# Linear attention, feed-forward and window attention over eight batches

A Trainium2 kernel in raw Bass, and a series of changes to it. Each change is traced through the code, then its result is given.

The kernel passes eight batches of 1024 rows by 128 features through `linear_attention`, `feed_forward` and `window_attention`, with DRAM tensors between the stages. In each stage `turns` runs a software pipeline: `turn(k, s)` computes the middle of batch `k`, the tail (normalisation, residual, store) of batch `k - 1` and the head (load, normalisation, transpose) of batch `k + 1`. Buffers such as `x`, `xn` and `z` in `linear_attention` come in pairs indexed by `s` and `1 - s`. Inside a block each engine runs its own queue, and only semaphore counts order one engine against another; `clear` sets the semaphores back to zero between blocks. In `linear_attention` the loaded batch lands in `fresh`, from which the Vector engine normalises and GpSimd copies to `x` for the residual addition two turns later.

## The inputs

The reference program's inputs, by name, type and shape:

~~~text
L0_attn_inputs: float32 [8, 1024, 128]
L0_attn_W_Q: float32 [128, 1024]
L0_attn_W_K: float32 [128, 1024]
L0_attn_W_V: float32 [128, 1024]
L0_attn_W_fc: float32 [1024, 128]
L0_attn_gamma: float32 [128]
L0_attn_beta: float32 [128]
L0_ffn_w1_w: float32 [512, 128]
L0_ffn_w1_s: float32 [512]
L0_ffn_w2_w: float32 [512, 128]
L0_ffn_w2_s: float32 [512]
L0_ffn_h1_w: float32 [512, 512]
L0_ffn_h1_s: float32 [512]
L0_ffn_h2_w: float32 [512, 512]
L0_ffn_h2_s: float32 [512]
L0_ffn_w3_w: float32 [128, 512]
L0_ffn_w3_s: float32 [128]
L1_attn_Wqkv: float32 [384, 128]
L1_attn_bqkv: float32 [384]
L1_attn_Wgate: float32 [128, 128]
L1_attn_bgate: float32 [128]
L1_attn_Wout: float32 [128, 128]
L1_attn_bout: float32 [128]
L1_attn_pos_bias: float32 [68, 16]
L1_attn_offsets: int32 [68]
L1_ffn_w1_w: float32 [512, 128]
L1_ffn_w1_s: float32 [512]
L1_ffn_w2_w: float32 [512, 128]
L1_ffn_w2_s: float32 [512]
L1_ffn_h1_w: float32 [512, 512]
L1_ffn_h1_s: float32 [512]
L1_ffn_h2_w: float32 [512, 512]
L1_ffn_h2_s: float32 [512]
L1_ffn_w3_w: float32 [128, 512]
L1_ffn_w3_s: float32 [128]
~~~

## The kernel

This version passes the check below. Parts that the changes do not touch are left out, as marked.

~~~python
import numpy as np
from contextlib import ExitStack
import concourse.bass as bass
from concourse import mybir
F32 = mybir.dt.float32
F32R = mybir.dt.float32r
I32 = mybir.dt.int32
ALU = mybir.AluOpType
ACT = mybir.ActivationFunctionType
AX = mybir.AxisListType
P = 128
B, N, D = 8, 1024, 128
NT = N // P
CH = 512
NC = N // CH
H0, DK = 16, 64
NF = H0 * DK // P
HID = 512
NB = HID // P
H1, HD = 16, 8
NG, GH = 4, 4
NOFF = 68
REACH = 192
WIN = P + REACH
TAB = P + WIN
EPS = 1e-5
DEN_EPS = 1e-8
FAR = 1e30
def f32(ap):
    return ap.bitcast(F32)
class Norm:
    def __init__(self, nc, sb, sem, tag):
# ... lines 33 to 40 left out
        self.rstd_ready = sem(f"{tag}_rstd_ready")
    def statistics(self, src, tiles=range(NT)):
        for t in tiles:
            self.nc.vector.bn_stats(self.stats[:, t, :], src[:, t, 0:D]).then_inc(self.stats_done, 1)
    def moments(self, dve):
        dve.wait_ge(self.stats_done, NT)
        for t in range(NT):
            self.nc.vector.bn_aggr(self.mean_var[:, t, :], self.stats[:, t, :]).then_inc(self.moments_done, 1)
    def root(self, pool, minus_half):
        pool.wait_ge(self.moments_done, NT)
        self.nc.gpsimd.tensor_scalar(self.var_eps[:, :], self.mean_var[:, :, 1], EPS, None,
                                     ALU.add).then_inc(self.eps_added, 1)
        pool.wait_ge(self.eps_added, 1)
        self.nc.gpsimd.tensor_tensor(self.rstd[:, :], self.var_eps[:, :], minus_half,
                                     ALU.pow).then_inc(self.rstd_ready, 1)
    def apply(self, dve, out, src, done, tiles=range(NT)):
        dve.wait_ge(self.moments_done, NT)
        dve.wait_ge(self.rstd_ready, 1)
        for t in tiles:
            self.nc.vector.tensor_scalar(out[:, t, 0:D], src[:, t, 0:D], self.mean_var[:, t, 0:1],
                                         self.rstd[:, t:t + 1], ALU.subtract, ALU.mult).then_inc(done, 1)
def turns(nc, sems, turn, head, tail):
    head()
    clear(nc, sems)
    turn(0, 0, has_tail=False)
    clear(nc, sems)
    with nc.Fori(0, B // 2 - 1) as i:
        for s in (1, 0):
            turn(i * 2 + (2 - s), s)
            clear(nc, sems)
    turn(B - 1, 1, has_head=False)
    clear(nc, sems)
    tail()
    clear(nc, sems)
def rows(ap, k):
    return ap[k].rearrange("(t p) d -> p t d", p=P)
def split(nc, eng, hi, lo, x, done, base):
# ... lines 78 to 80 left out
def clear(nc, sems):
    with nc.Block() as block:
        @block.sync
        def _(sp):
            for s in sems:
                sp.sem_clear(s)
def linear_attention(nc, x_in, x_out, W_Q, W_K, W_VT, W_fc, gamma, beta, c_ident, c_headcol, c_headsel):
    with ExitStack() as ctx:
        def sb(name, shape, dt=F32):
            return ctx.enter_context(nc.sbuf_tensor("la_" + name, shape, dt))
        sems = []
        def sem(name):
            s = ctx.enter_context(nc.semaphore("la_" + name))
            sems.append(s)
            return s
        ps = ctx.enter_context(nc.psum_tensor("la_ps", [P, 8, CH], F32))
        ident = sb("ident", [P, P])
        wq_hi, wq_lo = sb("wq_hi", [P, H0 * DK], F32R), sb("wq_lo", [P, H0 * DK], F32R)
        wk_hi, wk_lo = sb("wk_hi", [P, H0 * DK], F32R), sb("wk_lo", [P, H0 * DK], F32R)
        wvt, wfc = sb("wvt", [P, NF, D]), sb("wfc", [P, NF, D])
        wvfc = sb("wvfc", [P, H0, D])
        headcol = sb("headcol", [P, NF, 32])
        headsel = sb("headsel", [P, NF, P], F32R)
        gamma_b, beta_b = sb("gamma_b", [P, D]), sb("beta_b", [P, D])
        minus_half = sb("minus_half", [P, NT])
        x = [sb(f"x{i}", [P, NT, D]) for i in range(2)]
        fresh = sb("fresh", [P, NT, D])
        xn = [sb(f"xn{i}", [P, NT, D + 1]) for i in range(2)]
        xt_hi = [sb(f"xt_hi{i}", [P, N], F32R) for i in range(2)]
        xt_lo = [sb(f"xt_lo{i}", [P, N], F32R) for i in range(2)]
        z = [sb(f"z{i}", [P, NT, D]) for i in range(2)]
        kn = sb("kn", [P, 2, H0 * DK])
        kx = sb("kx", [P, NF, D + 1])
        ksum_col = sb("ksum_col", [P, NF, 32])
        kxt = sb("kxt", [P, NF, P])
        m = sb("m", [P, NF, D])
        q = sb("q", [P, NF, N])
        den = [sb(f"den{c}", [P, P]) for c in range(NC)]
        rden = [sb(f"rden{c}", [P, P]) for c in range(NC)]
        rden_hi, rden_lo = sb("rden_hi", [P, NC, 4, P], F32R), sb("rden_lo", [P, NC, 4, P], F32R)
        norm_in = Norm(nc, sb, sem, "norm_in")
        norm_sum = Norm(nc, sb, sem, "norm_sum")
        norm_out = Norm(nc, sb, sem, "norm_out")
        w_in = sem("w_in")
        w_ready = sem("w_ready")
        wvfc_mm = sem("wvfc_mm")
        x_loaded = sem("x_loaded")
        xn_ready = sem("xn_ready")
        xt_mm = sem("xt_mm")
        xt_hi_ready = sem("xt_hi_ready")
# ... lines 131 to 146 left out
        qd_ready = sem("qd_ready")
        out_mm = sem("out_mm")
        z_normed = sem("z_normed")
        affine = sem("affine")
        y_ready = sem("y_ready")
        stored = sem("stored")
        with nc.Block() as block:
            @block.sync
            def _(sp):
                sp.dma_start(q[:, 0, :], W_Q).then_inc(w_in, 16)
                sp.dma_start(q[:, 1, :], W_K).then_inc(w_in, 16)
                sp.dma_start(wvt[:, :, :], W_VT.rearrange("(f p) d -> p f d", p=P)).then_inc(w_in, 16)
                sp.dma_start(wfc[:, :, :], W_fc.rearrange("(f p) d -> p f d", p=P)).then_inc(w_in, 16)
                sp.dma_start(ident[:, :], c_ident).then_inc(w_in, 16)
                sp.dma_start(headcol[:, :, :], c_headcol.rearrange("p (f c) -> p f c", f=NF)).then_inc(w_in, 16)
                sp.dma_start(q[:, 2, :], c_headsel).then_inc(w_in, 16)
                sp.dma_start(gamma_b[:, :], gamma.rearrange("(a d) -> a d", a=1).broadcast_to([P, D])).then_inc(w_in, 16)
                sp.dma_start(beta_b[:, :], beta.rearrange("(a d) -> a d", a=1).broadcast_to([P, D])).then_inc(w_in, 16)
            @block.gpsimd
            def _(pool):
                nc.gpsimd.memset(minus_half[:, :], -0.5)
                for i in range(2):
                    nc.gpsimd.memset(xn[i][:, :, D:D + 1], 1.0)
            @block.vector
            def _(dve):
                nc.vector.memset(rden_hi[:, :, :, :].bitcast(F32), 0.0)
                nc.vector.memset(rden_lo[:, :, :, :].bitcast(F32), 0.0)
                dve.wait_ge(w_in, 9 * 16)
                split(nc, dve, wq_hi[:, :], wq_lo[:, :], q[:, 0, :], w_ready, 0)
                split(nc, dve, wk_hi[:, :], wk_lo[:, :], q[:, 1, :], w_ready, 2)
                nc.vector.tensor_copy(headsel[:, :, :].rearrange("p f c -> p (f c)"), q[:, 2, :])
                for n in range(H0 // 4):
                    dve.wait_ge(wvfc_mm, n + 1)
                    nc.vector.tensor_copy(wvfc[:, 4 * n:4 * n + 4, :].rearrange("p h d -> p (h d)"), ps[:, n, :])
            @block.tensor
            def _(pe):
                pe.wait_ge(w_in, 9 * 16)
                for n in range(H0):
                    s, f = n // NF, n % NF
                    mm = pe.matmul(ps[:, n // 4, (n % 4) * D:(n % 4 + 1) * D], wvt[64 * s:64 * s + 64, f, :],
                                   wfc[64 * s:64 * s + 64, f, :], start=True, stop=True)
                    if n % 4 == 3:
                        mm.then_inc(wvfc_mm, 1)
        clear(nc, sems)
        def head_dve(dve, s):
            dve.wait_ge(x_loaded, 16)
            norm_in.statistics(fresh)
            norm_in.moments(dve)
            norm_in.apply(dve, xn[s], fresh, xn_ready)
        def head_pe(pe, s, bank):
            for t in range(NT):
                pe.wait_ge(xn_ready, t + 1)
                pe.transpose(ps[:, bank + t // 4, (t % 4) * P:(t % 4 + 1) * P], xn[s][:, t, 0:D],
                             ident[:, :]).then_inc(xt_mm, 1)
        def head_act(act, s, bank):
            for c in range(NC):
                act.wait_ge(xt_mm, 4 * (c + 1))
                nc.scalar.copy(xt_hi[s][:, c * CH:(c + 1) * CH], ps[:, bank + c, :]).then_inc(xt_hi_ready, 1)
        def head_lower(dve, s, bank):
            for c in range(NC):
                dve.wait_ge(xt_hi_ready, c + 1)
                nc.vector.tensor_tensor(xt_lo[s][:, c * CH:(c + 1) * CH], ps[:, bank + c, :],
                                        f32(xt_hi[s][:, c * CH:(c + 1) * CH]), ALU.subtract).then_inc(xt_ready, 1)
        def tail_dve(dve, s):
            norm_sum.statistics(z[s])
            norm_sum.moments(dve)
            norm_sum.apply(dve, z[s], z[s], z_normed)
            dve.wait_ge(z_normed, NT)
            nc.vector.tensor_tensor(z[s][:, :, :], z[s][:, :, :],
                                    gamma_b[:, None, :].broadcast_to([P, NT, D]), ALU.mult).then_inc(affine, 1)
            dve.wait_ge(affine, 1)
            nc.vector.tensor_tensor(z[s][:, :, :], z[s][:, :, :],
                                    beta_b[:, None, :].broadcast_to([P, NT, D]), ALU.add).then_inc(affine, 1)
            dve.wait_ge(affine, 2)
            norm_out.statistics(z[s])
            norm_out.moments(dve)
            norm_out.apply(dve, z[s], z[s], z_normed)
            dve.wait_ge(z_normed, 2 * NT)
            nc.vector.tensor_tensor(z[s][:, :, :], x[s][:, :, :], z[s][:, :, :], ALU.add).then_inc(y_ready, 1)
        def tail_pool(pool):
            norm_sum.root(pool, minus_half[:, :])
            norm_out.root(pool, minus_half[:, :])
        def tail_store(sp, k, s):
            sp.wait_ge(y_ready, 1)
            sp.dma_start(rows(x_out, k), z[s][:, :, :]).then_inc(stored, 16)
        def head():
            with nc.Block() as block:
                @block.sync
                def _(sp):
                    sp.dma_start(fresh[:, :, :], rows(x_in, 0)).then_inc(x_loaded, 16)
                @block.gpsimd
                def _(pool):
                    norm_in.root(pool, minus_half[:, :])
                    pool.wait_ge(x_loaded, 16)
                    nc.gpsimd.tensor_copy(x[0][:, :, :], fresh[:, :, :])
                @block.scalar
                def _(act):
                    head_act(act, 0, 6)
                @block.vector
                def _(dve):
                    head_dve(dve, 0)
                    head_lower(dve, 0, 6)
                @block.tensor
                def _(pe):
                    head_pe(pe, 0, 6)
        def tail():
            with nc.Block() as block:
                @block.sync
                def _(sp):
                    tail_store(sp, B - 1, 1)
                    sp.wait_ge(stored, 16)
                @block.gpsimd
                def _(pool):
                    tail_pool(pool)
                @block.vector
                def _(dve):
                    tail_dve(dve, 1)
        def turn(k, s, has_head=True, has_tail=True):
            with nc.Block() as block:
                @block.sync
                def _(sp):
                    if has_head:
                        sp.dma_start(fresh[:, :, :], rows(x_in, k + 1)).then_inc(x_loaded, 16)
                    if has_tail:
                        tail_store(sp, k - 1, 1 - s)
                        sp.wait_ge(stored, 16)
                @block.gpsimd
                def _(pool):
                    if has_tail:
                        tail_pool(pool)
                    if has_head:
                        norm_in.root(pool, minus_half[:, :])
                        if has_tail:
                            pool.wait_ge(y_ready, 1)
                        pool.wait_ge(x_loaded, 16)
                        nc.gpsimd.tensor_copy(x[1 - s][:, :, :], fresh[:, :, :])
                @block.scalar
                def _(act):
                    for t in range(NT):
                        for c in range(2):
                            n = 2 * t + c
                            act.wait_ge(k_mm, n + 1)
                            if t >= 2 and c == 0:
                                act.wait_ge(kx_mm, t - 1)
                            nc.scalar.activation(kn[:, t % 2, c * CH:(c + 1) * CH], ps[:, n % 4, :],
                                                 ACT.Sigmoid).then_inc(k_ready, 1)
                    for n in range(NF * NC):
                        c, f = n // NF, n % NF
                        act.wait_ge(q_mm, n + 1)
                        nc.scalar.activation(q[:, f, c * CH:(c + 1) * CH], ps[:, n % 4, :],
                                             ACT.Sigmoid).then_inc(q_ready, 1)
                        if n == 5:
                            for i in range(2):
                                act.wait_ge(kxt_mm, 4 * (i + 1))
                                nc.scalar.copy(kxt[:, 4 * i:4 * i + 4, :].rearrange("p f d -> p (f d)"),
                                               ps[:, 6 + i, :]).then_inc(kxt_ready, 1)
                        if n == 9:
                            for i in range(2):
                                act.wait_ge(m_mm, 4 * (i + 1))
                                nc.scalar.copy(m[:, 4 * i:4 * i + 4, :].rearrange("p f d -> p (f d)"),
                                               ps[:, 6 + i, :]).then_inc(m_ready, 1)
                    if has_head:
                        head_act(act, 1 - s, 6)
                @block.vector
                def _(dve):
                    if has_tail:
                        tail_dve(dve, 1 - s)
                    if has_head:
                        head_dve(dve, 1 - s)
                    dve.wait_ge(kx_mm, NT)
                    for f in range(NF // 2):
                        nc.vector.tensor_copy(kx[:, 2 * f:2 * f + 2, :],
                                              ps[:, 4 + f, 0:2 * (D + 1)].rearrange("p (a d) -> p a d", a=2)
                                              ).then_inc(kx_copied, 1)
                    dve.wait_ge(kx_copied, NF // 2)
                    nc.vector.tensor_tensor(ksum_col[:, :, :], headcol[:, :, :],
                                            kx[:, :, D:D + 1].broadcast_to([P, NF, 32]), ALU.mult).then_inc(ksum_ready, 1)
                    def invert(c):
                        dve.wait_ge(den_mm, c + 1)
                        nc.vector.tensor_scalar(den[c][:, :], ps[:, 4 + c, 0:P], DEN_EPS, None,
                                                ALU.add).then_inc(den_step, 1)
                        dve.wait_ge(den_step, 6 * c + 1)
                        nc.vector.reciprocal(rden[c][:, :], den[c][:, :]).then_inc(den_step, 1)
                        dve.wait_ge(den_step, 6 * c + 2)
                        for g in range(4):
                            nc.vector.tensor_copy(rden_hi[32 * g:32 * g + 32, c, g, :],
                                                  rden[c][32 * g:32 * g + 32, :]).then_inc(den_step, 1)
                        dve.wait_ge(den_step, 6 * c + 6)
                        for g in range(4):
                            nc.vector.tensor_tensor(rden_lo[32 * g:32 * g + 32, c, g, :], rden[c][32 * g:32 * g + 32, :],
                                                    f32(rden_hi[32 * g:32 * g + 32, c, g, :]),
                                                    ALU.subtract).then_inc(rden_ready, 1)
                    invert(0)
                    for n in range(NF * NC):
                        c, f = n // NF, n % NF
                        dve.wait_ge(spread_mm, n + 1)
                        cols = slice(c * CH, (c + 1) * CH)
                        nc.vector.tensor_tensor(q[:, f, cols], q[:, f, cols], ps[:, n % 4, :],
                                                ALU.mult).then_inc(qd_ready, 1)
                        if n == 3:
                            invert(1)
                        if n == NF - 1 and has_head:
                            head_lower(dve, 1 - s, 6)
                    for c in range(NC):
                        dve.wait_ge(out_mm, 4 * (c + 1))
                        nc.vector.tensor_tensor(z[s][:, 4 * c:4 * c + 4, :],
                                                ps[:, 6 + c, :].rearrange("p (t d) -> p t d", t=4),
                                                xn[s][:, 4 * c:4 * c + 4, 0:D], ALU.add)
                @block.tensor
                def _(pe):
                    def three(out, lhs, rhs):
                        pe.matmul(out, lhs[0], rhs[0], start=True, stop=False)
                        pe.matmul(out, lhs[0], rhs[1], start=False, stop=False)
                        return pe.matmul(out, lhs[1], rhs[0], start=False, stop=True)
                    def k_times_x(t):
                        pe.wait_ge(k_ready, 2 * t + 2)
                        for f in range(NF):
                            mm = pe.matmul(ps[:, 4 + f // 2, (f % 2) * (D + 1):(f % 2 + 1) * (D + 1)],
                                           kn[:, t % 2, f * P:(f + 1) * P], xn[s][:, t, :],
                                           start=(t == 0 and f % 2 == 0), stop=(t == NT - 1), skip_group_check=True)
                        mm.then_inc(kx_mm, 1)
                    for t in range(NT):
                        toks = slice(t * P, (t + 1) * P)
# ... lines 370 to 384 left out
                    def times_wvfc():
                        pe.wait_ge(kxt_ready, 2)
                        for f in range(NF):
                            for h in range(2):
                                mm = pe.matmul(ps[64 * h:64 * h + 64, 6 + f // 4, (f % 4) * P:(f % 4 + 1) * P],
                                               kxt[:, f, 64 * h:64 * h + 64], wvfc[:, NF * h + f, :],
                                               start=True, stop=True)
                            mm.then_inc(m_mm, 1)
                    def den_of(n):
                        c, f = n // NF, n % NF
                        pe.wait_ge(q_ready, n + 1)
                        pe.wait_ge(ksum_ready, 1)
                        for g in range(4):
                            mm = pe.matmul(ps[32 * g:32 * g + 32, 4 + c, 0:P], ksum_col[:, f, :],
                                           q[:, f, c * CH + P * g:c * CH + P * (g + 1)],
                                           start=(f == 0), stop=(f == NF - 1))
                        if f == NF - 1:
                            mm.then_inc(den_mm, 1)
                    LAG = 4
                    for n in range(NF * NC):
# ... lines 405 to 414 left out
                        if n == 7:
                            times_wvfc()
                        if n >= LAG:
                            den_of(n - LAG)
                    for n in range(NF * NC - LAG, NF * NC):
                        den_of(n)
                    def spread(n):
                        c, f = n // NF, n % NF
                        if n >= 4:
                            pe.wait_ge(qd_ready, n - 3)
                        else:
                            pe.wait_ge(q_ready, NF * NC - 3 + n)
                        pe.wait_ge(rden_ready, 4 * (c + 1))
                        pe.matmul(ps[:, n % 4, :], headsel[:, f, :],
                                  rden_hi[:, c, :, :].rearrange("p a n -> p (a n)"), start=True, stop=False)
                        pe.matmul(ps[:, n % 4, :], headsel[:, f, :],
                                  rden_lo[:, c, :, :].rearrange("p a n -> p (a n)"),
                                  start=False, stop=True).then_inc(spread_mm, 1)
                    def out_of(t):
                        c = t // 4
                        pe.wait_ge(qd_ready, NF * (c + 1))
                        if has_head:
                            pe.wait_ge(xt_ready, c + 1)
                        for f in range(NF):
                            mm = pe.matmul(ps[:, 6 + c, (t % 4) * D:(t % 4 + 1) * D], q[:, f, t * P:(t + 1) * P],
                                           m[:, f, :], start=(f == 0), stop=(f == NF - 1))
                        mm.then_inc(out_mm, 1)
                    for n in range(4):
                        spread(n)
                    pe.wait_ge(m_ready, 2)
                    if has_head:
                        head_pe(pe, 1 - s, 6)
                    for n in range(4, NF + 4):
                        spread(n)
                    for t in range(4):
                        out_of(t)
                        spread(NF + 4 + t)
                    for t in range(4, NT):
                        out_of(t)
        turns(nc, sems, turn, head, tail)
def feed_forward(nc, tag, x_in, x_out, w1t, w1s, w2t, w2s, h1t, h1s, h2t, h2s, w3t, w3s, c_ident):
    with ExitStack() as ctx:
        def sb(name, shape, dt=F32):
            return ctx.enter_context(nc.sbuf_tensor(tag + name, shape, dt))
        sems = []
        def sem(name):
            s = ctx.enter_context(nc.semaphore(tag + name))
            sems.append(s)
            return s
        ps = ctx.enter_context(nc.psum_tensor(tag + "ps", [P, 8, CH], F32))
        ident = sb("ident", [P, P])
        w1, w2 = sb("w1", [P, HID], F32R), sb("w2", [P, HID], F32R)
        h1, h2 = sb("h1", [P, NB, HID], F32R), sb("h2", [P, NB, HID], F32R)
        w3 = sb("w3", [P, NB, D], F32R)
        raw = sb("raw", [P, 2 * HID + 2 * NB * HID + NB * D])
        s1, s2, s3, s4 = (sb(f"s{i}", [P, NB]) for i in range(4))
        s5 = sb("s5", [P, D])
        minus_half = sb("minus_half", [P, NT])
        x = [sb(f"x{i}", [P, NT, D]) for i in range(2)]
        fresh = sb("fresh", [P, NT, D])
        xn = sb("xn", [P, NT, D])
        xt_hi = [sb(f"xt_hi{i}", [P, N], F32R) for i in range(2)]
        xt_lo = [sb(f"xt_lo{i}", [P, N], F32R) for i in range(2)]
# ... lines 478 to 481 left out
        full = sb("full", [P, 3, CH])
        norm_in = Norm(nc, sb, sem, "norm_in")
        norm_out = Norm(nc, sb, sem, "norm_out")
        w_in = sem("w_in")
        x_loaded = sem("x_loaded")
        xn_ready = sem("xn_ready")
        xt_mm = sem("xt_mm")
        xt_hi_ready = sem("xt_hi_ready")
# ... lines 490 to 498 left out
        gelu_lo = sem("gelu_lo")
        out_mm = sem("out_mm")
        late_out_mm = sem("late_out_mm")
        late_z_ready = sem("late_z_ready")
        z_normed = sem("z_normed")
        y_ready = sem("y_ready")
        stored = sem("stored")
        o1, o2 = 2 * HID, 2 * HID + NB * HID
        o3 = o2 + NB * HID
        with nc.Block() as block:
            @block.sync
            def _(sp):
                sp.dma_start(raw[:, 0:HID], w1t).then_inc(w_in, 16)
                sp.dma_start(raw[:, HID:o1], w2t).then_inc(w_in, 16)
                sp.dma_start(raw[:, o1:o2].rearrange("p (k o) -> p k o", k=NB),
                             h1t.rearrange("(k p) o -> p k o", p=P)).then_inc(w_in, 16)
                sp.dma_start(raw[:, o2:o3].rearrange("p (k o) -> p k o", k=NB),
                             h2t.rearrange("(k p) o -> p k o", p=P)).then_inc(w_in, 16)
                sp.dma_start(raw[:, o3:].rearrange("p (k o) -> p k o", k=NB),
                             w3t.rearrange("(k p) o -> p k o", p=P)).then_inc(w_in, 16)
                for s, src in ((s1, w1s), (s2, w2s), (s3, h1s), (s4, h2s)):
                    sp.dma_start(s[:, :], src).then_inc(w_in, 16)
                sp.dma_start(s5[:, :], w3s.rearrange("(a d) -> a d", a=1).broadcast_to([P, D])).then_inc(w_in, 16)
                sp.dma_start(ident[:, :], c_ident).then_inc(w_in, 16)
            @block.gpsimd
            def _(pool):
                nc.gpsimd.memset(minus_half[:, :], -0.5)
            @block.vector
            def _(dve):
                dve.wait_ge(w_in, 11 * 16)
                nc.vector.tensor_copy(w1[:, :], raw[:, 0:HID])
                nc.vector.tensor_copy(w2[:, :], raw[:, HID:o1])
                nc.vector.tensor_copy(h1[:, :, :].rearrange("p k o -> p (k o)"), raw[:, o1:o2])
                nc.vector.tensor_copy(h2[:, :, :].rearrange("p k o -> p (k o)"), raw[:, o2:o3])
                nc.vector.tensor_copy(w3[:, :, :].rearrange("p k o -> p (k o)"), raw[:, o3:])
        clear(nc, sems)
        SRC = ((None, 0, 2), (None, 1, 0))
        DST = ((0, 2, 1), (1, 0, 2))
        TR = 6
        def bank_of(n):
            return 6 + n if n < 2 else (n - 2) % 6
        LAST_UP = (6, 7, 5)
        def head_pe(pe, s):
            for t in range(NT):
                pe.wait_ge(xn_ready, t + 1)
                pe.transpose(ps[:, TR + t // 4, (t % 4) * P:(t % 4 + 1) * P], xn[:, t, :],
                             ident[:, :]).then_inc(xt_mm, 1)
        def head_act(act, s, c):
            act.wait_ge(xt_mm, 4 * (c + 1))
            nc.scalar.copy(xt_hi[s][:, c * CH:(c + 1) * CH], ps[:, TR + c, :]).then_inc(xt_hi_ready, 1)
        def head_lower(dve, s, c):
            dve.wait_ge(xt_hi_ready, c + 1)
            nc.vector.tensor_tensor(xt_lo[s][:, c * CH:(c + 1) * CH], ps[:, TR + c, :],
                                    f32(xt_hi[s][:, c * CH:(c + 1) * CH]), ALU.subtract).then_inc(xt_ready, 1)
        first, second = range(NT // 2), range(NT // 2, NT)
        def tail_step(dve, s, i):
            if i == 0:
                norm_out.statistics(z[s], first)
            elif i == 1:
                norm_out.statistics(z[s], second)
# ... lines 559 to 564 left out
            elif i == 5:
                dve.wait_ge(z_normed, NT)
                nc.vector.tensor_tensor(z[s][:, :, :], x[s][:, :, :], z[s][:, :, :], ALU.add).then_inc(y_ready, 1)
        def head_step(dve, s, i):
            if i == 0:
                dve.wait_ge(x_loaded, 16)
                norm_in.statistics(fresh, first)
            elif i == 1:
# ... lines 573 to 577 left out
            elif i == 4:
                norm_in.apply(dve, xn, fresh, xn_ready, second)
        def out_of(pe, c, t, done):
            src, toks = DST[c][2], slice(t * P, (t + 1) * P)
            for k_ in range(NB):
                pe.matmul(ps[:, TR + c, t * D:(t + 1) * D], hid_hi[src][:, k_, toks],
                          w3[:, k_, :], start=(k_ == 0), stop=False)
                mm = pe.matmul(ps[:, TR + c, t * D:(t + 1) * D], hid_lo[src][:, k_, toks],
                               w3[:, k_, :], start=False, stop=(k_ == NB - 1))
            mm.then_inc(done, 1)
        def z_of(dve, s, c, done):
            dve.wait_ge(done, 4)
# ... lines 590 to 594 left out
        def tail_store(sp, k, s):
            sp.wait_ge(y_ready, 1)
            sp.dma_start(rows(x_out, k), z[s][:, :, :]).then_inc(stored, 16)
        def head():
            with nc.Block() as block:
                @block.sync
                def _(sp):
                    sp.dma_start(fresh[:, :, :], rows(x_in, 0)).then_inc(x_loaded, 16)
                @block.gpsimd
                def _(pool):
                    norm_in.root(pool, minus_half[:, :])
                    pool.wait_ge(x_loaded, 16)
                    nc.gpsimd.tensor_copy(x[0][:, :, :], fresh[:, :, :])
                @block.scalar
                def _(act):
                    for c in range(NC):
                        head_act(act, 0, c)
                @block.vector
                def _(dve):
                    for i in range(5):
                        head_step(dve, 0, i)
                    for c in range(NC):
                        head_lower(dve, 0, c)
                @block.tensor
                def _(pe):
                    head_pe(pe, 0)
        def tail():
            with nc.Block() as block:
                @block.sync
                def _(sp):
                    tail_store(sp, B - 1, 1)
                    sp.wait_ge(stored, 16)
                @block.gpsimd
                def _(pool):
                    norm_out.root(pool, minus_half[:, :])
                @block.vector
                def _(dve):
                    late_z(dve, 1)
                    dve.wait_ge(late_z_ready, 1)
                    for i in range(6):
                        tail_step(dve, 1, i)
                @block.tensor
                def _(pe):
                    for t in range(4):
                        out_of(pe, 1, t, late_out_mm)
        def turn(k, s, has_head=True, has_tail=True):
            with nc.Block() as block:
                @block.sync
                def _(sp):
                    if has_head:
                        sp.dma_start(fresh[:, :, :], rows(x_in, k + 1)).then_inc(x_loaded, 16)
                    if has_tail:
                        tail_store(sp, k - 1, 1 - s)
                        sp.wait_ge(stored, 16)
                @block.gpsimd
                def _(pool):
                    if has_head:
                        norm_in.root(pool, minus_half[:, :])
                    if has_tail:
                        norm_out.root(pool, minus_half[:, :])
                        pool.wait_ge(y_ready, 1)
                    if has_head:
                        pool.wait_ge(x_loaded, 16)
                        nc.gpsimd.tensor_copy(x[1 - s][:, :, :], fresh[:, :, :])
                @block.scalar
# ... lines 660 to 723 left out
                def _(pe):
# ... lines 725 to 736 left out
                    for n in range(2 * NB * NC):
# ... lines 738 to 751 left out
                        for k_ in range(NB):
                            pe.matmul(ps[:, bank_of(n), :], w[:, k_, o * P:(o + 1) * P], hid_hi[src][:, k_, :],
                                      start=(k_ == 0), stop=False)
                            mm = pe.matmul(ps[:, bank_of(n), :], w[:, k_, o * P:(o + 1) * P], hid_lo[src][:, k_, :],
                                           start=False, stop=(k_ == NB - 1))
                        mm.then_inc(hid_mm, 1)
                        if has_head and n == 5:
                            head_pe(pe, 1 - s)
# ... lines 760 to 765 left out
def window_attention(nc, x_in, x_out, WqkvT, bqkv, WgateT, bgate, WoutT, bout, pos_bias, offsets,
                     c_ident, c_dist, c_ones_rows, c_turned, table, parts):
    with ExitStack() as ctx:
        def sb(name, shape, dt=F32):
            return ctx.enter_context(nc.sbuf_tensor("wa_" + name, shape, dt))
        sems = []
        def sem(name):
            s = ctx.enter_context(nc.semaphore("wa_" + name))
            sems.append(s)
            return s
        ps = ctx.enter_context(nc.psum_tensor("wa_ps", [P, 8, CH], F32))
        BY_VECTOR = (2, 2, 2, 4)
# ... lines 778 to 867 left out
        with nc.Block() as block:
# ... lines 869 to 894 left out
            def _(pool):
                nc.gpsimd.memset(minus_half[:, :], -0.5)
                nc.gpsimd.memset(ones[:, :], 1.0).then_inc(w_ready, 1)
                nc.gpsimd.memset(vp[:, :, :, :], 0.0).then_inc(w_ready, 1)
                pool.wait_ge(w_ready, 2)
                nc.gpsimd.memset(vp[:, :, :, HD:HD + 1], 1.0)
                nc.gpsimd.memset(negtop[:, :, :], 0.0)
# ... lines 902 to 932 left out
            def _(pe):
                pe.wait_ge(w_ready, 1)
                pe.wait_ge(hit_ready, 3)
                for n in range(2):
                    cols = slice(n * TAB, (n + 1) * TAB)
                    pe.matmul(ps[0:H1, n, 0:TAB], pos[:, :], hit[:, cols], start=True, stop=True)
                    pe.matmul(ps[0:H1, 2 + n, 0:TAB], ones[:, :], hit[:, cols], start=True, stop=True).then_inc(table_mm, 1)
                pe.wait_ge(table_in, 3 * 16)
                for n in range(2 * H1):
                    h = n % H1
                    if n < H1:
                        src = bias_qk[:, h, :]
                    elif h < 3 * GH:
                        src = prob[:, h * WIN:(h + 1) * WIN]
                    else:
                        src = junk[:, h - 3 * GH, :]
                    if n >= 4:
                        pe.wait_ge(flip_copied, 2 * (n - 3))
                    pe.matmul(ps[:, 4 + n % 4, 0:WIN], turned, src, start=True, stop=True).then_inc(flip_mm, 1)
        clear(nc, sems)
        QP = (0, 0, 1)
        KP = (0, 1, 0)
        TOPS, PROBS = 0, 1
# ... lines 956 to 972 left out
        TR = 6
        def head_norm(dve, s, stored_before):
            dve.wait_ge(x_loaded, 16)
            norm_in.statistics(x[s])
            norm_in.moments(dve)
# ... lines 978 to 980 left out
        def head_pe(pe):
            for t in range(NT):
                pe.wait_ge(xn_ready, t + 1)
                pe.transpose(ps[:, TR + t // 4, (t % 4) * P:(t % 4 + 1) * P], xn[:, t, :],
                             ident[:, :]).then_inc(xt_mm, 1)
# ... lines 986 to 989 left out
        def head_lower(dve):
            for c in range(NC):
                dve.wait_ge(xt_hi_ready, c + 1)
                nc.vector.tensor_tensor(xt_lo[:, c * CH:(c + 1) * CH], ps[:, TR + c, :],
                                        f32(xt_hi[:, c * CH:(c + 1) * CH]), ALU.subtract).then_inc(xt_ready, 1)
# ... lines 995 to 1023 left out
        def tail_out(pe):
            for t in range(NT):
                if t % 4 == 0:
                    pe.wait_ge(flat_t_ready, t // 4 + 1)
                pe.matmul(ps[:, TR + t // 4, (t % 4) * D:(t % 4 + 1) * D], flat_t[:, t * P:(t + 1) * P],
                          wout[:, :], start=True, stop=True).then_inc(out_mm, 1)
        def tail_z(dve):
            for c in range(NC):
                dve.wait_ge(out_mm, 4 * (c + 1))
                nc.vector.tensor_tensor(z[:, 4 * c:4 * c + 4, :],
                                        ps[:, TR + c, :].rearrange("p (t d) -> p t d", t=4),
# ... lines 1035 to 1039 left out
        def tail_residual(dve, s):
            norm_out.apply(dve, z, z, z_normed)
            dve.wait_ge(z_normed, NT)
            nc.vector.tensor_tensor(z[:, :, :], x[s][:, :, :], z[:, :, :], ALU.add).then_inc(y_ready, 1)
        def tail_store(sp, k):
            sp.wait_ge(y_ready, 1)
            sp.dma_start(rows(x_out, k), z[:, :, :]).then_inc(stored, 16)
        def head():
            with nc.Block() as block:
                @block.sync
                def _(sp):
                    sp.dma_start(x[0][:, :, :], rows(x_in, 0)).then_inc(x_loaded, 16)
                @block.gpsimd
                def _(pool):
                    norm_in.root(pool, minus_half[:, :])
                @block.scalar
                def _(act):
                    head_act(act)
                @block.vector
                def _(dve):
                    head_norm(dve, 0, False)
                    head_lower(dve)
                @block.tensor
                def _(pe):
                    head_pe(pe)
        def tail():
            with nc.Block() as block:
                @block.sync
                def _(sp):
                    tail_store(sp, B - 1)
                    sp.wait_ge(stored, 16)
                @block.gpsimd
                def _(pool):
                    norm_out.root(pool, minus_half[:, :])
                @block.scalar
                def _(act):
                    tail_act(act)
                @block.vector
                def _(dve):
                    tail_gate(dve, 1)
                    tail_z(dve)
                    tail_norm(dve, 1)
                    tail_residual(dve, 1)
                @block.tensor
                def _(pe):
                    back(pe, last_back_mm)
                    tail_flat_t(pe)
                    tail_out(pe)
        def turn(k, s, has_head=True, has_tail=True):
            with nc.Block() as block:
                @block.sync
                def _(sp):
                    sp.wait_ge(qk_ready, 8)
                    sp.dma_start(parts[0].rearrange("a p n -> p a n"), f32(qk_hi[:, :, :])).then_inc(parts_out, 16)
                    sp.dma_start(parts[1].rearrange("a p n -> p a n"), f32(qk_lo[:, :, :])).then_inc(parts_out, 16)
                    sp.wait_ge(parts_out, 32)
                    for r in range(3):
                        sp.dma_start(f32(qcat[32 * r:32 * r + 32, :, :]),
                                     parts[QP[r], 0].rearrange("(g r) n -> r g n", g=NG)).then_inc(q_in, 16)
                    for g in range(NG):
                        if g == 3:
                            sp.wait_ge(s_mm, scores_done(PROBS, 0, NT - 1, GH - 1))
                        for r in range(3):
                            for i in range(GH):
                                row = 32 * g + HD * i
                                sp.dma_start(f32(kz[32 * r + HD * i:32 * r + HD * (i + 1), g % 3, i, :]),
                                             parts[KP[r], 1, row:row + HD, :]).then_inc(k_in[g % 3], 16)
                    if has_tail:
                        tail_store(sp, k - 1)
                    if has_head:
                        sp.dma_start(x[1 - s][:, :, :], rows(x_in, k + 1)).then_inc(x_loaded, 16)
                    if has_tail:
                        sp.wait_ge(stored, 16)
                @block.gpsimd
                def _(pool):
                    nc.gpsimd.memset(f32(qcat[96:128, :, :]), 0.0).then_inc(rows_zero, 1)
                    pool.wait_ge(rows_zero, 1)
                    if has_tail:
                        norm_out.root(pool, minus_half[:, :])
                    if has_head:
                        norm_in.root(pool, minus_half[:, :])
# ... lines 1121 to 1229 left out
                def _(pe):
# ... lines 1231 to 1270 left out
                    def scores_for_probs(g, j):
                        cols = queries_of(j)
                        for i in range(GH):
# ... lines 1274 to 1278 left out
                            if not by_vector:
                                m = tensor_heads.index(GH * g + i)
                                pe.matmul(out, ident_r[:, :], bias_kq_hi[:, m, 0:cols], start=False, stop=False)
                                mm = pe.matmul(out, ident_r[:, :], bias_kq_lo[:, m, 0:cols], start=False, stop=True)
                            mm.then_inc(s_mm, 1)
                    def weighted(g, j):
                        n = g * NT + j
# ... lines 1286 to 1289 left out
                        for c in range(NC):
# ... lines 1291 to 1294 left out
                            for i in range(GH):
                                mm = pe.matmul(ps[32 * i:32 * i + 32, 4 + c, a - c * CH:z_ - c * CH],
                                               vp[:, j, GH * g + i, :], prob_of[:, n % 3, i, a - first:z_ - first],
                                               start=opens, stop=(j == NT - 1), skip_group_check=True)
                        mm.then_inc(pv_mm, 1)
                    for r in range(NG + 1):
                        if r < NG:
# ... lines 1302 to 1330 left out
def build(nc, a, out):
    mid = [nc.dram_tensor(f"x_after_{i}", (B, N, D), F32).ap() for i in range(3)]
    table = nc.dram_tensor("bias_by_distance", (H1, 2, TAB), F32).ap()
    parts = nc.dram_tensor("q_k_parts", (2, 2, P, N), F32).ap()
# ... lines 1335 to 1355 left out
def kernel(**inputs):
# ... lines 1357 to 1374 left out
    aps = {k: nc.dram_tensor(f"in_{k}", v.shape, mybir.dt.from_np(v.dtype), kind="ExternalInput").ap()
           for k, v in arrays.items()}
    out = nc.dram_tensor("out_x", (B, N, D), F32, kind="ExternalOutput").ap()
# ... lines 1378 to 1381 left out
~~~

## The check

Each version is built for the chip and then run in the instruction-level simulator with its race detector on. The run must end, and the outputs must be finite and agree with the reference within bounds. A version can fail by a data race (a PSUM bank conflict among them), a semaphore race, a deadlock, NaN or inf, wrong values, a read of memory that it has not written, or a refusal by the build. The simulator fills memory that was never written with NaN and refuses most reads of bytes that still belong to an earlier tile.

## Change 1, to the kernel above

~~~diff
--- before.py
+++ after.py
@@ -190,9 +190,9 @@
         clear(nc, sems)
         def head_dve(dve, s):
             dve.wait_ge(x_loaded, 16)
-            norm_in.statistics(fresh)
+            norm_in.statistics(x[s])
             norm_in.moments(dve)
-            norm_in.apply(dve, xn[s], fresh, xn_ready)
+            norm_in.apply(dve, xn[s], x[s], xn_ready)
         def head_pe(pe, s, bank):
             for t in range(NT):
                 pe.wait_ge(xn_ready, t + 1)
~~~

The change makes `head_dve` take its statistics and its normalisation from `x[s]` instead of `fresh`, while the loads and the GpSimd copy stay as they were. Two things are to be checked: whether `x[s]` holds the batch's rows by the time `norm_in.statistics` reads it behind `x_loaded`, and whether the GpSimd `tensor_copy` into that buffer is ordered against the reads in `norm_in.apply`.

In `head()` the sync queue loads batch 0 into `fresh` and adds 16 to `x_loaded`. `head_dve(dve, 0)` passes `dve.wait_ge(x_loaded, 16)` and issues eight `bn_stats` on `x[0]`. The setup block writes no `x`, so the only writer of `x[0]` up to the end of `head()` is `nc.gpsimd.tensor_copy(x[0][:, :, :], fresh[:, :, :])`. On the GpSimd queue that copy stands behind `norm_in.root`, which opens with `pool.wait_ge(self.moments_done, NT)`. The eight `moments_done` need eight `stats_done`, and those come from the `bn_stats` themselves. The copy therefore cannot start until all eight reads of `x[0]` are over, and the first `bn_stats` reads a buffer that nothing has written.

`apply` waits for `moments_done` and for `rstd_ready`, which the `pow` in `root` raises. The copy comes next on GpSimd, and its `pool.wait_ge(x_loaded, 16)` is already met. It increments nothing and waits for no `xn_ready`, so its writes and the reads in `apply` are unordered. This second fault lies behind the statistics, which reach the unwritten `x[0]` first.

Verdict: it reads memory that it has not written, or goes out of bounds.

Result: the version read memory that it had not written, or went out of bounds.

~~~text
RuntimeError: Attempt to read data for sbuf tensor la_x0 (id: 19) accessed memory that's uninitialized
~~~

## Change 2, to the kernel above

~~~diff
--- before.py
+++ after.py
@@ -190,9 +190,9 @@
         clear(nc, sems)
         def head_dve(dve, s):
             dve.wait_ge(x_loaded, 16)
-            norm_in.statistics(fresh)
+            norm_in.statistics(x[s])
             norm_in.moments(dve)
-            norm_in.apply(dve, xn[s], fresh, xn_ready)
+            norm_in.apply(dve, xn[s], x[s], xn_ready)
         def head_pe(pe, s, bank):
             for t in range(NT):
                 pe.wait_ge(xn_ready, t + 1)
@@ -233,12 +233,10 @@
             with nc.Block() as block:
                 @block.sync
                 def _(sp):
-                    sp.dma_start(fresh[:, :, :], rows(x_in, 0)).then_inc(x_loaded, 16)
+                    sp.dma_start(x[0][:, :, :], rows(x_in, 0)).then_inc(x_loaded, 16)
                 @block.gpsimd
                 def _(pool):
                     norm_in.root(pool, minus_half[:, :])
-                    pool.wait_ge(x_loaded, 16)
-                    nc.gpsimd.tensor_copy(x[0][:, :, :], fresh[:, :, :])
                 @block.scalar
                 def _(act):
                     head_act(act, 0, 6)
@@ -265,10 +263,11 @@
             with nc.Block() as block:
                 @block.sync
                 def _(sp):
+                    if has_tail:
+                        tail_store(sp, k - 1, 1 - s)
                     if has_head:
-                        sp.dma_start(fresh[:, :, :], rows(x_in, k + 1)).then_inc(x_loaded, 16)
-                    if has_tail:
-                        tail_store(sp, k - 1, 1 - s)
+                        sp.dma_start(x[1 - s][:, :, :], rows(x_in, k + 1)).then_inc(x_loaded, 16)
+                    if has_tail:
                         sp.wait_ge(stored, 16)
                 @block.gpsimd
                 def _(pool):
@@ -276,10 +275,6 @@
                         tail_pool(pool)
                     if has_head:
                         norm_in.root(pool, minus_half[:, :])
-                        if has_tail:
-                            pool.wait_ge(y_ready, 1)
-                        pool.wait_ge(x_loaded, 16)
-                        nc.gpsimd.tensor_copy(x[1 - s][:, :, :], fresh[:, :, :])
                 @block.scalar
                 def _(act):
                     for t in range(NT):
@@ -343,7 +338,7 @@
                         cols = slice(c * CH, (c + 1) * CH)
                         nc.vector.tensor_tensor(q[:, f, cols], q[:, f, cols], ps[:, n % 4, :],
                                                 ALU.mult).then_inc(qd_ready, 1)
-                        if n == 3:
+                        if n == 0:
                             invert(1)
                         if n == NF - 1 and has_head:
                             head_lower(dve, 1 - s, 6)
@@ -430,27 +425,26 @@
                         pe.matmul(ps[:, n % 4, :], headsel[:, f, :],
                                   rden_lo[:, c, :, :].rearrange("p a n -> p (a n)"),
                                   start=False, stop=True).then_inc(spread_mm, 1)
-                    def out_of(t):
-                        c = t // 4
+                    def out_of(c):
                         pe.wait_ge(qd_ready, NF * (c + 1))
                         if has_head:
                             pe.wait_ge(xt_ready, c + 1)
-                        for f in range(NF):
-                            mm = pe.matmul(ps[:, 6 + c, (t % 4) * D:(t % 4 + 1) * D], q[:, f, t * P:(t + 1) * P],
-                                           m[:, f, :], start=(f == 0), stop=(f == NF - 1))
-                        mm.then_inc(out_mm, 1)
-                    for n in range(4):
+                        for t in range(4 * c, 4 * c + 4):
+                            for f in range(NF):
+                                mm = pe.matmul(ps[:, 6 + c, (t % 4) * D:(t % 4 + 1) * D], q[:, f, t * P:(t + 1) * P],
+                                               m[:, f, :], start=(f == 0), stop=(f == NF - 1))
+                            mm.then_inc(out_mm, 1)
+                    for n in range(NF):
                         spread(n)
                     pe.wait_ge(m_ready, 2)
                     if has_head:
                         head_pe(pe, 1 - s, 6)
-                    for n in range(4, NF + 4):
+                    for n in range(NF, NF + 4):
                         spread(n)
-                    for t in range(4):
-                        out_of(t)
-                        spread(NF + 4 + t)
-                    for t in range(4, NT):
-                        out_of(t)
+                    out_of(0)
+                    for n in range(NF + 4, 2 * NF):
+                        spread(n)
+                    out_of(1)
         turns(nc, sems, turn, head, tail)
 def feed_forward(nc, tag, x_in, x_out, w1t, w1s, w2t, w2s, h1t, h1s, h2t, h2s, w3t, w3s, c_ident):
     with ExitStack() as ctx:
~~~

The change loads batches straight into `x`, drops the GpSimd copies, stores before loading, runs `invert(1)` after the first product, and regroups `spread`, `head_pe` and `out_of`. Two things are to be checked: whether the load into `x[1 - s]` starts only after `tail_dve` has last read it, and whether the new PE order and the DVE order wait on `qd_ready`, `spread_mm` and `xt_ready` without a cycle.

`tail_dve(dve, 1 - s)` reads `x[1 - s]` only in its closing addition, which raises `y_ready`. On the sync queue `tail_store` now comes first and holds at `sp.wait_ge(y_ready, 1)`, so the load into `x[1 - s]` is issued after that read. The only other engine that the tail waits for is GpSimd, where `tail_pool` comes first, so the wait ends. Turn 0 has no tail and `x[1]` has no earlier reader. `head_dve` follows the tail on the Vector queue and waits for the load's 16.

Product 0 waits for `spread_mm` 1, and `spread(0)` stands behind every `den_of`. The Trainium skill's page "TensorE: Matmul & The Clock Gate" states that matmuls complete in program order, so `invert(1)` finds `den_mm` at 2. `spread(4)` to `spread(7)` need `qd_ready` 1 to 4, from products whose spreads are already issued. `head_pe` needs only `m_ready` and `xn_ready`, so `head_lower` after product 7 gets its transposes. `spread(8)` to `spread(11)` need `qd_ready` 5 to 8, `out_of(0)` needs 8 and `xt_ready` 1, `spread(12)` to `spread(15)` need 9 to 12, and `out_of(1)` needs 16. Each wait looks only backwards.

Verdict: it passes the check.

Result: the version passed the check.

## Change 3, to the kernel above

~~~diff
--- before.py
+++ after.py
@@ -343,7 +343,7 @@
                         cols = slice(c * CH, (c + 1) * CH)
                         nc.vector.tensor_tensor(q[:, f, cols], q[:, f, cols], ps[:, n % 4, :],
                                                 ALU.mult).then_inc(qd_ready, 1)
-                        if n == 3:
+                        if n == 0:
                             invert(1)
                         if n == NF - 1 and has_head:
                             head_lower(dve, 1 - s, 6)
~~~

The change moves the call of `invert(1)` on the Vector engine from after the fourth product with `q` to after the first. Two things are to be checked: whether `den_mm` reaches 2 without PE first needing a `qd_ready` count that comes after `invert(1)`, and whether the `rden_ready` counts still tell `spread` that its half of `rden_hi` and `rden_lo` is complete.

`invert(1)` begins with `dve.wait_ge(den_mm, c + 1)`, a wait for 2. `den_mm` is raised by `den_of(7)` and `den_of(15)`, whose waits are on `q_ready` and `ksum_ready`. All sixteen `den_of` calls precede `spread(0)` on PE. Product 0 has itself waited for `spread_mm` 1, and matmuls complete in program order (the Trainium skill, "TensorE: Matmul & The Clock Gate"), so both increments have landed when `invert(1)` is reached. PE's first need of `qd_ready` is in `spread(4)`, for count 1, which product 0 gives before `invert(1)`. Products 1 to 3 need `spread(1)` to `spread(3)`, which PE issues without any `qd_ready`.

Each `invert` adds 4 to `rden_ready`. `spread(0)` waited for 4 before product 0 could run, so those four belong to `invert(0)`, and 8 means both halves. `spread(0)` to `spread(7)` read index `c` = 0 of `rden_hi` and `rden_lo`, while `invert(1)` writes index 1; `spread(8)` waits for 8. `invert(1)` reads bank 5, while the spreads write banks 0 to 3 and `head_pe` banks 6 and 7.

Verdict: it passes the check.

Result: the version passed the check.
